# A change to a kernel

A Trainium2 kernel in raw Bass. Each change is traced through the code before it is run; then its result is given, and at the end why.

## The inputs

From the reference program:

~~~python
kernel_name = 'mk_seq_preln_d2_jaxref_r8_b31a83'
~~~

The reference program's inputs, by name, type and shape:

~~~text
L0_attn_x: float32 [16, 256, 128]
L0_attn_Wqkv: float32 [128, 384]
L0_attn_bqkv: float32 [384]
L0_attn_Wout: float32 [128, 128]
L0_attn_bout: float32 [128]
L0_ffn_wf: float32 [128, 128]
L0_ffn_uf: float32 [128, 128]
L0_ffn_bf: float32 [128]
L0_ffn_wi: float32 [128, 128]
L0_ffn_ui: float32 [128, 128]
L0_ffn_bi: float32 [128]
L0_ffn_wc: float32 [128, 128]
L0_ffn_uc: float32 [128, 128]
L0_ffn_bc: float32 [128]
L0_ffn_wo: float32 [128, 128]
L0_ffn_uo: float32 [128, 128]
L0_ffn_bo: float32 [128]
L0_ffn_in_c: float32 [128]
L1_attn_w_qkv: float32 [384, 128]
L1_attn_w_out: float32 [128, 128]
L1_ffn_Wr: float32 [128, 16]
L1_ffn_br: float32 [16]
L1_ffn_W1: float32 [16, 128, 256]
L1_ffn_b1: float32 [16, 256]
L1_ffn_W2: float32 [16, 256, 128]
L1_ffn_b2: float32 [16, 128]
~~~

## The kernel

This version passes the check below. Parts that the changes do not touch are left out, as marked.

~~~python
from contextlib import ExitStack
import concourse.bass as bass
from concourse import mybir
F32 = mybir.dt.float32
BF16 = mybir.dt.bfloat16
I32 = mybir.dt.int32
U32 = mybir.dt.uint32
ALU = mybir.AluOpType
ACT = mybir.ActivationFunctionType
AX = mybir.AxisListType
P = 128
B = 16
S = 256
D = 128
H = 16
HD = D // H
TT = S // P
EPS = 1e-5
NG = 4
SIDES = 2
SLOT = 16
WEIGHED_IN = {2: (0,), 3: (1,), 4: (2, 3), 6: (4,), 7: (5,)}
RING = 3
PARTS = 3
HALF = 2
ROWS = 64
MAX_ROW = ROWS - PARTS
PRODUCTS = 6
SCALE = HD ** -0.5
UNITS = 8
AHEAD = 5
DVE_BANK = (0, 1, 1, 1, 1, 0, 1, 1)
ROOT_STEPS = 6
TWO_ONES = 1.0 + 0x3F80 / 2 ** 23
class Signal:
    def __init__(self, nc, ctx, name, per=1):
        self.sem = ctx.enter_context(nc.semaphore(name))
        self.per = per
    def at(self, b, part=None):
        value = b * self.per + (self.per if part is None else part)
        assert not isinstance(value, int) or value > 0
        return value
    def due(self, b, part=None):
        value = b * self.per + (self.per if part is None else part)
        return not isinstance(value, int) or value > 0
def steady(eng, t):
    eng.nop(nofuse=True)
def inverse_root(t, pool, var, root, mark, b):
    y, u, v = root[:, 0, :], root[:, 1, :], root[:, 2, :]
    steady(pool, t)
    pool.tensor_scalar(v, var, EPS, None, ALU.add).then_inc(mark.sem, 1)
    pool.wait_ge(mark.sem, mark.at(b, 1))
    pool.tensor_tensor(y, v, t["power"][:, 0:TT], ALU.pow).then_inc(mark.sem, 1)
    pool.wait_ge(mark.sem, mark.at(b, 2))
    pool.tensor_tensor(u, y, y, ALU.mult).then_inc(mark.sem, 1)
    pool.wait_ge(mark.sem, mark.at(b, 3))
    pool.tensor_tensor(u, u, v, ALU.mult).then_inc(mark.sem, 1)
    pool.wait_ge(mark.sem, mark.at(b, 4))
    steady(pool, t)
    pool.tensor_scalar(u, u, -0.5, 1.5, ALU.mult, ALU.add).then_inc(mark.sem, 1)
    pool.wait_ge(mark.sem, mark.at(b, 5))
    pool.tensor_tensor(y, y, u, ALU.mult).then_inc(mark.sem, 1)
def identity(pool, t):
    pool.memset(t["power"][:, :], -0.5).then_inc(t["const_steps"].sem, 1)
    pool.memset(t["ident"][:, :], 0.0).then_inc(t["const_steps"].sem, 1)
    pool.wait_ge(t["const_steps"].sem, 2)
    pool.affine_select(out=t["ident"][:, :], in_=t["ident"][:, :], compare_op=ALU.not_equal, fill=1.0, base=0, pattern=[[-1, P]],
                       channel_multiplier=1).then_inc(t["consts"].sem, 1)
def constants(pool, t, w):
# ... lines 70 to 95 left out
def attention_and_recurrence(nc, ctx, t, out_dbg=None):
    def sb(name, shape, dt=F32):
        return ctx.enter_context(nc.sbuf_tensor(name, shape, dt))
    def sig(name, per=1):
        return Signal(nc, ctx, name, per)
    with ExitStack() as scope:
        def psum(name, cols=512):
            return scope.enter_context(nc.psum_tensor(name, [P, cols], F32))
        def tmp(name, shape, dt=F32):
            return scope.enter_context(nc.sbuf_tensor(name, shape, dt))
        X, XN2T, state, carry = t["X"], t["XN2T"], t["state"], t["carry"]
        ident, ident16 = t["ident"], t["ident16"]
# ... lines 108 to 114 left out
        stats1, mv1 = [tmp(f"stats1_{r}", [P, TT, 6]) for r in range(RING)], [tmp(f"mv1_{r}", [P, TT, 2]) for r in range(RING)]
        stats2, mv2 = [tmp(f"stats2_{r}", [P, TT, 6]) for r in range(RING)], [tmp(f"mv2_{r}", [P, TT, 2]) for r in range(RING)]
        root1, root2 = [tmp(f"root1_{r}", [P, 3, TT]) for r in range(RING)], [tmp(f"root2_{r}", [P, 3, TT]) for r in range(RING)]
        xn1 = [tmp(f"xn1_{r}", [P, TT, D]) for r in range(RING)]
        xn1T = [tmp(f"xn1T_{r}", [P, S]) for r in range(RING)]
        qk = [tmp(f"qk_{r}", [P, 2, S]) for r in range(RING)]
        part = tmp("part", [P, 2, PARTS, S], BF16)
        rest = tmp("rest", [P, 2, S])
        QS = [tmp(f"QS_{r}", [P, H // HALF, S], BF16) for r in range(RING)]
        KS = [tmp(f"KS_{r}", [P, H // HALF, S], BF16) for r in range(RING)]
        V = [tmp(f"V_{r}", [P, TT, H, 32]) for r in range(RING)]
# ... lines 126 to 130 left out
        OT = [tmp(f"OT_{r}", [P, SIDES, S]) for r in range(RING)]
# ... lines 132 to 139 left out
        p_exp = psum("p_exp", 1024)
# ... lines 141 to 143 left out
        scratch = [nc.dram_tensor(f"scratch_{r}", [2, PRODUCTS, HD, H * S], BF16).ap() for r in range(RING)]
        max_rows = nc.dram_tensor("max_rows", [PARTS, H, S], BF16).ap()
# ... lines 146 to 150 left out
        fill_set = [sig(f"stack_set{r}", 2) for r in range(RING)]
        stats_a, root_a, norm_a = sig("stats_a", 4), sig("root_a", ROOT_STEPS), sig("norm_a", 2)
        xnT_p, xnT_s = sig("xnT_p"), sig("xnT_s")
        qk_p, qk_s = sig("qk_p"), sig("qk_s", 2)
        v_p, v_s = sig("v_p"), sig("v_s")
        split = sig("split", 4)
# ... lines 157 to 174 left out
        LAST = B + 5
        PEEL = 6
        def pipeline(eng, iteration):
            rounds = (B - 2 - PEEL) // RING
            for n in range(-2, PEEL):
                iteration(n, n % RING)
            with eng.Fori(0, rounds, 1) as k:
                for c in range(RING):
                    iteration(k * RING + (PEEL + c), (PEEL + c) % RING)
            for n in range(PEEL + rounds * RING, LAST):
                iteration(n, n % RING)
        def active(n, lag):
            return not isinstance(n, int) or 0 <= n - lag < B
        def at(n, first):
            return isinstance(n, int) and n == first
        def unit_of(n, r, s):
            lag = 1 if s < UNITS - AHEAD else 0
            return n - lag, (r - lag) % RING, (s + AHEAD) % UNITS, active(n, lag)
        block = scope.enter_context(nc.Block())
        @block.sync
        def _(sp):
# ... lines 196 to 201 left out
            def iteration(n, r):
                for step in range(5):
                    for dst, src in t["w2_loads"][2 * step:2 * step + 2] if at(n, step + 1) else []:
                        sp.dma_start(dst[tuple(slice(None) for _ in dst.shape)], src).then_inc(t["w2"]["loaded"].sem, 16)
                def write_parts(b, q, step, pieces):
                    sp.wait_ge(split.sem, split.at(b, step))
                    to = scratch[q].rearrange("j s d (h t) -> j (d h) s t", t=S)
                    for side, i, lo, hi in pieces:
                        source = part[:, 1, i:i + hi - lo, :] if side else part[:, 0, i:i + 1, :].broadcast_to([P, hi - lo, S])
                        sp.dma_start(to[side][:, lo:hi, :], source).then_inc(parts_out.sem, 16)
                if active(n, -1):
                    b, q = n + 1, (r + 1) % RING
                    if stack_in.due(b - 1):
                        sp.wait_ge(stack_in.sem, stack_in.at(b - 1))
                    write_parts(b, q, 1, ((1, 0, 5, 6), (0, 0, 0, 3)))
                if active(n, 1):
                    sp.wait_ge(maxT_s.sem, maxT_s.at(n - 1))
                    sp.dma_start(max_rows.rearrange("i h t -> (i h) t"), maxT[:, :]).then_inc(maxrow_out.sem, 16)
                if active(n, -1):
                    write_parts(n + 1, (r + 1) % RING, 3, ((1, 0, 3, 5), (0, 1, 3, 5)))
                    write_parts(n + 1, (r + 1) % RING, 4, ((1, 0, 0, 3), (0, 2, 5, 6)))
                if active(n, 1):
                    b, q = n - 1, (r - 1) % RING
                    sp.wait_ge(maxrow_out.sem, maxrow_out.at(b))
                    sp.wait_ge(stack_in.sem, stack_in.at(b))
                    for u in range(HALF):
                        row = u * ROWS + MAX_ROW
                        sp.dma_start(QS[q][row:row + PARTS, :, :], max_rows[:, u * H // HALF:(u + 1) * H // HALF, :]).then_inc(maxrow_in.sem, 16)
                if active(n, -1):
                    b, q = n + 1, (r + 1) % RING
                    sp.wait_ge(parts_out.sem, parts_out.at(b))
                    if isinstance(n, int) and b < RING:
                        sp.wait_ge(fill_set[q].sem, fill_set[q].at(0))
                    if score_p.due(b - RING):
                        sp.wait_ge(score_p.sem, score_p.at(b - RING))
                    for side, stack in ((1, KS[q]), (0, QS[q])):
                        rows = scratch[q][side].rearrange("s d c -> (s d) c")
                        for u in range(HALF):
                            sp.dma_start(stack[u * ROWS:u * ROWS + PRODUCTS * HD, :, :], rows[:, u * H // HALF * S:(u + 1) * H // HALF * S])\
                                .then_inc(stack_in.sem, 16)
                if at(n, 1):
                    sp.dma_start(X[:, 20:2 * B, :], xv[:, 20:2 * B, :]).then_inc(x_in[0].sem, 16)
                    sp.dma_start(gates_w[:, :, :], t["gates_w"]).then_inc(w_in.sem, 16)
                    sp.dma_start(gates_u[:, :, :], t["gates_u"]).then_inc(w_in.sem, 16)
                    sp.dma_start(gates_b[:, :], t["gates_b"]).then_inc(w_in.sem, 16)
                    sp.dma_start(c_start[:, :], t["in_c"]).then_inc(w_in.sem, 16)
                steady(sp, t)
            pipeline(sp, iteration)
        @block.gpsimd
        def _(pool):
            identity(pool, t)
            def setup():
                pool.memset(zeros[:, :], 0.0).then_inc(setup_done.sem, 1)
                pool.wait_ge(w_in.sem, w_in.at(0))
                pool.tensor_scalar(gates_uh[:, :, :], gates_u[:, :, :], 0.5, None, ALU.mult).then_inc(setup_done.sem, 1)
                pool.tensor_scalar(gates_bh[:, :], gates_b[:, :], 0.5, None, ALU.mult).then_inc(setup_done.sem, 1)
                pool.wait_ge(setup_done.sem, 3)
                pool.tensor_scalar(state[:, :], zeros[:, :], c_start[:, 0:1], 2.0, ALU.add, ALU.mult)\
                    .then_inc(setup_done.sem, 1)
            def layer_norm(b, mv, root, dst, rt, nm):
                wide = lambda m: m.rearrange("p (i o) -> p i o", o=1).broadcast_to([P, TT, D])
                pool.wait_ge(rt.sem, rt.at(b))
                steady(pool, t)
                pool.tensor_tensor(dst[:, :, :], X[:, bass.ds(2 * b, 2), :], wide(mv[:, :, 0]), ALU.subtract).then_inc(nm.sem, 1)
                pool.wait_ge(nm.sem, nm.at(b, 1))
                pool.tensor_tensor(dst[:, :, :], dst[:, :, :], wide(root[:, 0, :]), ALU.mult).then_inc(nm.sem, 1)
            def split_max(b, q):
                pool.wait_ge(max_s.sem, max_s.at(b))
                if maxT_p.due(b - 1):
                    pool.wait_ge(maxT_p.sem, maxT_p.at(b - 1))
                hs = [maxpart[:, :, i, :] for i in range(PARTS)]
                full = negmax[q][:, :, :, :].rearrange("p i v h -> p i (v h)")
                steady(pool, t)
                pool.tensor_copy(hs[0], full).then_inc(msplit.sem, 1)
                pool.wait_ge(msplit.sem, msplit.at(b, 1))
                pool.tensor_tensor(maxrest[:, :, :], full, hs[0], ALU.subtract).then_inc(msplit.sem, 1)
                pool.wait_ge(msplit.sem, msplit.at(b, 2))
                steady(pool, t)
                pool.tensor_copy(hs[1], maxrest[:, :, :]).then_inc(msplit.sem, 1)
                pool.wait_ge(msplit.sem, msplit.at(b, 3))
                pool.tensor_tensor(hs[2], maxrest[:, :, :], hs[1], ALU.subtract).then_inc(msplit.sem, 1)
            def iteration(n, r):
                if active(n, 1):
                    split_max(n - 1, (r - 1) % RING)
                if active(n, -1):
                    b, q = n + 1, (r + 1) % RING
                    pool.wait_ge(qk_s.sem, qk_s.at(b))
                    if parts_out.due(b - 1):
                        pool.wait_ge(parts_out.sem, parts_out.at(b - 1))
                    steady(pool, t)
                    pool.tensor_copy(part[:, :, 0, :], qk[q][:, :, :]).then_inc(split.sem, 1)
                    pool.wait_ge(split.sem, split.at(b, 1))
                    pool.tensor_tensor(rest[:, :, :], qk[q][:, :, :], part[:, :, 0, :], ALU.subtract).then_inc(split.sem, 1)
                    pool.wait_ge(split.sem, split.at(b, 2))
                    steady(pool, t)
                    pool.tensor_copy(part[:, :, 1, :], rest[:, :, :]).then_inc(split.sem, 1)
                    pool.wait_ge(split.sem, split.at(b, 3))
                    pool.tensor_tensor(part[:, :, 2, :], rest[:, :, :], part[:, :, 1, :], ALU.subtract).then_inc(split.sem, 1)
                if active(n, 4):
                    b = n - 4
                    pool.wait_ge(xn2T_s.sem, xn2T_s.at(b))
                    steady(pool, t)
                    pool.tensor_copy(XN2T[:, b, :], xn2T[:, :]).then_inc(xn2T_k.sem, 1)
                if active(n, -2):
                    b, q = n + 2, (r + 2) % RING
                    pool.wait_ge(stats_a.sem, stats_a.at(b))
                    inverse_root(t, pool, mv1[q][:, :, 1], root1[q], root_a, b)
                    if xnT_p.due(b - RING):
                        pool.wait_ge(xnT_p.sem, xnT_p.at(b - RING))
                    layer_norm(b, mv1[q], root1[q], xn1[q], root_a, norm_a)
                if at(n, -2):
                    pool.wait_ge(qk_w_in.sem, qk_w_in.at(0))
                    pool.tensor_scalar(bqk_s[:, :], bqk[:, :], SCALE, None, ALU.mult).then_inc(bias_set.sem, 1)
                if at(n, 0):
                    constants(pool, t, t["w2"])
                if at(n, 3):
                    setup()
                if active(n, 2):
                    b, q = n - 2, (r - 2) % RING
                    if x1_s.due(b - RING):
                        pool.wait_ge(x1_s.sem, x1_s.at(b - RING))
                    steady(pool, t)
                    pool.tensor_tensor(xb[q][:, :, :], X[:, bass.ds(2 * b, 2), :],
                                       bo[:, :].rearrange("p (o d) -> p o d", o=1).broadcast_to([P, TT, D]), ALU.add)\
                        .then_inc(xb_s.sem, 1)
                if active(n, 3):
                    b, q = n - 3, r
                    pool.wait_ge(stats_b.sem, stats_b.at(b))
                    inverse_root(t, pool, mv2[q][:, :, 1], root2[q], root_b, b)
                    if xn2T_p.due(b - RING):
                        pool.wait_ge(xn2T_p.sem, xn2T_p.at(b - RING))
                    layer_norm(b, mv2[q], root2[q], xn2[q], root_b, norm_b)
            pipeline(pool, iteration)
        @block.vector
        def _(dve):
            def layer_stats(b, stats, mv, st, prev_norm):
                steady(dve, t)
                for i in range(TT):
                    dve.bn_stats(stats[:, i, :], X[:, 2 * b + i, :]).then_inc(st.sem, 1)
                if prev_norm.due(b - RING):
                    dve.wait_ge(prev_norm.sem, prev_norm.at(b - RING))
                for i in range(TT):
                    dve.wait_ge(st.sem, st.at(b, 1 + i))
                    steady(dve, t)
                    dve.bn_aggr(mv[:, i, :], stats[:, i, :]).then_inc(st.sem, 1)
            def row_max(b, q, u, buf):
                i, hp = u // 4, u % 4
                dve.wait_ge(max_p.sem, max_p.at(b, u + 1))
                if u == 0:
                    if msplit.due(b - RING):
                        dve.wait_ge(msplit.sem, msplit.at(b - RING))
                dve.tensor_reduce(negmax[q][:, i, :, 2 * hp:2 * hp + 2], p_dve[buf][:, :].rearrange("p (v w k) -> p v w k", v=HALF, k=S),
                                  AX.X, ALU.max, negate=True).then_inc(max_s.sem, 1)
            def step_cell(b):
                dve.wait_ge(gfi_s.sem, gfi_s.at(b))
                if at(b, 0):
                    dve.wait_ge(setup_done.sem, 4)
                dve.wait_ge(gc_s.sem, gc_s.at(b))
                dve.scalar_tensor_tensor(out=carried[:, :, :], in0=gate[:, :, :], scalar=1.0, in1=carry[:, :, :], op0=ALU.add, op1=ALU.mult)\
                    .then_inc(cell.sem, 1)
                dve.wait_ge(cell.sem, cell.at(b, 1))
                dve.scalar_tensor_tensor(out=state[:, :], in0=carried[:, 0, :], scalar=0.5, in1=carried[:, 1, :], op0=ALU.mult, op1=ALU.add)\
                    .then_inc(cell.sem, 1)
            def quotient(b, i):
                dve.wait_ge(OQ_p.sem, OQ_p.at(b, i + 1))
                if onT_p.due(b - 1):
                    dve.wait_ge(onT_p.sem, onT_p.at(b - 1))
                heads = p_dve[0][:, 0:S].rearrange("p (h c) -> p h c", c=SLOT)
                dve.reciprocal(rz[:, i, :], heads[:, :, HD]).then_inc(rz_s.sem, 1)
                dve.wait_ge(rz_s.sem, rz_s.at(b, i + 1))
                dve.tensor_tensor(on[:, i, :].rearrange("p (h d) -> p h d", d=HD), heads[:, :, 0:HD],
                                  rz[:, i, :].rearrange("p (h o) -> p h o", o=1).broadcast_to([P, H, HD]), ALU.mult)\
                    .then_inc(on_s.sem, 1)
            def iteration(n, r):
                for i in range(4):
                    if at(n, (-2, -1, 0, 2)[i]):
                        dve.wait_ge(x_in[i].sem, 16)
                if at(n, PEEL - 1):
                    dve.wait_ge(x_in[0].sem, 32)
                for s in range(8):
                    b, q, u, on_now = unit_of(n, r, s)
                    if on_now:
                        row_max(b, q, u, DVE_BANK[s])
                    if s == 0 and active(n, 5):
                        step_cell(n - 5)
                    if s in (1, 2) and active(n, 3):
                        quotient(n - 3, s - 1)
                    if s == 3 and active(n, 0):
                        dve.wait_ge(v_p.sem, v_p.at(n))
                        if pv_p.due(n - RING):
                            dve.wait_ge(pv_p.sem, pv_p.at(n - RING))
                        if isinstance(n, int) and n < RING:
                            dve.wait_ge(t["v_set"].sem, 2 * n + 2)
                        if at(n, 0):
                            dve.wait_ge(bv_in.sem, bv_in.at(0))
                        dve.tensor_tensor(V[r][:, :, :, SLOT:SLOT + HD], p_dve[0][:, 0:S].rearrange("p (i h d) -> p i h d", i=TT, d=HD),
                                          bv[:, :].rearrange("p (o h d) -> p o h d", o=1, d=HD).broadcast_to([P, TT, H, HD]), ALU.add)\
                            .then_inc(v_s.sem, 1)
                    if s == 4 and active(n, -2):
                        q = (r + 2) % RING
                        layer_stats(n + 2, stats1[q], mv1[q], stats_a, norm_a)
                    for q in range(RING):
                        if s == 5 and at(n, (-2, -1, -1)[q]):
                            dve.memset(QS[q][:, :, :].bitcast(F32), 0.0).then_inc(fill_set[q].sem, 1)
                            dve.memset(KS[q][:, :, :].bitcast(F32), TWO_ONES).then_inc(fill_set[q].sem, 1)
                            dve.memset(V[q][:, :, :, :], 0.0).then_inc(t["v_set"].sem, 1)
                            dve.wait_ge(t["v_set"].sem, 2 * q + 1)
                            dve.memset(V[q][:, :, :, SLOT + HD:SLOT + HD + 1], 1.0).then_inc(t["v_set"].sem, 1)
                    if s == 6 and active(n, 3):
                        b = n - 3
                        dve.wait_ge(proj_p.sem, proj_p.at(b))
                        dve.wait_ge(xb_s.sem, xb_s.at(b))
                        dve.tensor_tensor(X[:, bass.ds(2 * b, 2), :], p_dve[0][:, 0:S].rearrange("p (i d) -> p i d", i=TT), xb[r][:, :, :], ALU.add)\
                            .then_inc(x1_s.sem, 1)
                    if s == 7 and active(n, 3):
                        b = n - 3
                        dve.wait_ge(x1_s.sem, x1_s.at(b))
                        layer_stats(b, stats2[r], mv2[r], stats_b, norm_b)
            pipeline(dve, iteration)
        @block.scalar
        def _(act):
# ... lines 423 to 429 left out
            def later_loads():
                act.dma_start(bo[:, :], t["bout"].partition_broadcast(P)).then_inc(w_in.sem, 16)
                act.dma_start(Wout[:, :], t["Wout"]).then_inc(w_in.sem, 16)
            def iteration(n, r):
                for s in range(8):
# ... lines 435 to 451 left out
                    if s == 1 and active(n, -1):
                        b, q = n + 1, (r + 1) % RING
                        act.wait_ge(qk_p.sem, qk_p.at(b))
                        if split.due(b - RING):
                            act.wait_ge(split.sem, split.at(b - RING))
                        if at(b, 0):
                            act.wait_ge(bias_set.sem, 1)
                        for j, sc in enumerate((SCALE, 1.0)):
                            act.activation(qk[q][:, j, :], p_misc[:, j * S:(j + 1) * S], ACT.Identity,
                                           bias=(bqk_s if j == 0 else bqk)[:, j:j + 1], scale=sc).then_inc(qk_s.sem, 1)
                        if at(n, 0):
                            later_loads()
# ... lines 464 to 472 left out
                    if s == 3 and active(n, 3):
                        b = n - 3
                        act.wait_ge(onT_p.sem, onT_p.at(b))
                        if proj_p.due(b - 1):
                            act.wait_ge(proj_p.sem, proj_p.at(b - 1))
                        act.activation(onT[:, :], (p_misc if active(n, 2) else p_exp)[:, 0:S], ACT.Copy).then_inc(onT_s.sem, 1)
                    if s == 4 and active(n, 1):
                        b = n - 1
# ... lines 481 to 492 left out
                    if s == 7 and active(n, 4):
                        b = n - 4
                        act.wait_ge(gc_p.sem, gc_p.at(b))
                        act.activation(carry[:, 1, :], (p_misc if active(n, 2) else p_out)[:, 0:S], ACT.Tanh, bias=gates_b[:, 2:3]).then_inc(gc_s.sem, 1)
            def copy_out(b, q, side):
                act.wait_ge(pv_p.sem, pv_p.at(b, 4 * side + 4))
                if side == 0:
                    if OQ_p.due(b - RING):
                        act.wait_ge(OQ_p.sem, OQ_p.at(b - RING))
                act.activation(OT[q][:, side, :], p_out[:, 0:S], ACT.Copy).then_inc(OT_s.sem, 1)
            pipeline(act, iteration)
        @block.tensor
        def _(pe):
            def scores(b, q, s):
                g, kt = s // 2, s % 2
                if prob_s.due(b, s):
                    pe.wait_ge(prob_s.sem, prob_s.at(b, s))
                for w in range(2):
                    for v in range(HALF):
                        rows, h = slice(v * ROWS, (v + 1) * ROWS), 2 * g + w
                        mm = pe.matmul(p_exp[:, (2 * v + w) * S:(2 * v + w + 1) * S], KS[q][rows, h, kt * P:(kt + 1) * P], QS[q][rows, h, :],
                                       start=True, stop=True)
                mm.then_inc(score_p.sem, 1)
# ... lines 516 to 530 left out
            def maxima(b, q, u, buf):
                i, hp = u // 4, u % 4
                for w in range(2):
                    for v in range(HALF):
                        rows, h = slice(v * ROWS, v * ROWS + MAX_ROW), 2 * hp + w
                        mm = pe.matmul(p_dve[buf][:, (2 * v + w) * S:(2 * v + w + 1) * S], QS[q][rows, h, i * P:(i + 1) * P], KS[q][rows, h, :],
                                       start=True, stop=True)
                mm.then_inc(max_p.sem, 1)
            def bank_free(n, s):
                if s == 0:
                    if active(n, 4):
                        pe.wait_ge(x1_s.sem, x1_s.at(n - 4))
                    else:
                        pe.wait_ge(max_s.sem, max_s.at(n - 1, 3))
                elif s == 1:
                    pe.wait_ge(max_s.sem, max_s.at(n - 1, 5))
                elif s == 2:
                    pe.wait_ge(max_s.sem, max_s.at(n - 1, 7))
                elif s == 3:
                    if active(n, 1):
                        pe.wait_ge(max_s.sem, max_s.at(n - 1))
                elif s == 4:
                    pe.wait_ge(max_s.sem, max_s.at(n, 1))
                elif s == 5:
                    pe.wait_ge(v_s.sem, v_s.at(n))
                elif s == 6:
                    pe.wait_ge(max_s.sem, max_s.at(n, 2))
                elif s == 7:
                    pe.wait_ge(max_s.sem, max_s.at(n, 4))
            def turn(dst, src):
                for i in range(TT):
                    mm = pe.transpose(dst[:, i * P:(i + 1) * P], src[:, i, :], ident[:, :])
                return mm
            def for_act(n, r, s):
                b3, b4 = n - 3, n - 4
                if s == 0 and active(n, -1):
                    c, qc = n + 1, (r + 1) % RING
                    pe.wait_ge(norm_a.sem, norm_a.at(c))
                    if active(n, 5):
                        pe.wait_ge(gc_s.sem, gc_s.at(n - 5))
                    elif active(n, 2):
                        pe.wait_ge(maxT_s.sem, maxT_s.at(n - 2))
                    elif active(n, 0):
                        pe.wait_ge(qk_s.sem, qk_s.at(n))
                    turn(p_misc, xn1[qc]).then_inc(xnT_p.sem, 1)
                if s == 1 and active(n, -1):
                    c, qc = n + 1, (r + 1) % RING
# ... lines 578 to 583 left out
                if s == 2 and active(n, 4):
                    pe.wait_ge(norm_b.sem, norm_b.at(b4))
                    if active(n, -1):
                        pe.wait_ge(qk_s.sem, qk_s.at(n + 1))
                    elif not active(n, 3):
                        pe.wait_ge(gfi_s.sem, gfi_s.at(n - 5))
# ... lines 590 to 592 left out
                if s == 3 and active(n, 3):
# ... lines 594 to 598 left out
                    else:
                        pe.wait_ge(qk_s.sem, qk_s.at(n + 1))
                    turn(p_misc if active(n, 2) else p_exp, on).then_inc(onT_p.sem, 1)
                if s == 4 and active(n, 1):
                    pe.wait_ge(msplit.sem, msplit.at(n - 1))
# ... lines 604 to 607 left out
                    else:
                        pe.wait_ge(qk_s.sem, qk_s.at(n + 1))
                    steady(pe, t)
                    for i in range(TT):
# ... lines 612 to 659 left out
                    mm.then_inc(v_p.sem, 1)
                if s == (6 if active(n, 2) else 4) and active(n, 3):
                    pe.wait_ge(onT_s.sem, onT_s.at(b3))
                    if active(n, 0):
                        pe.wait_ge(max_s.sem, max_s.at(n, 3))
                    else:
                        pe.wait_ge(on_s.sem, on_s.at(b3))
                    if at(n, 3):
                        pe.wait_ge(w_in.sem, w_in.at(0))
                    for i in range(TT):
                        mm = pe.matmul(p_dve[0][:, i * P:(i + 1) * P], onT[:, i * P:(i + 1) * P], Wout[:, :], start=True, stop=True)
                    mm.then_inc(proj_p.sem, 1)
            def iteration(n, r):
                if at(n, -1):
                    pe.wait_ge(consts.sem, 1)
                for s in range(8):
                    if active(n, 2):
                        if s == 0:
                            pe.wait_ge(maxrow_in.sem, maxrow_in.at(n - 2))
                        scores(n - 2, (r - 2) % RING, s)
                    b, q, u, on_now = unit_of(n, r, s)
                    if on_now:
                        bank_free(n, s)
                        if u == 0:
                            pe.wait_ge(stack_in.sem, stack_in.at(b))
                            if isinstance(n, int) and n < RING:
                                pe.wait_ge(fill_set[q].sem, fill_set[q].at(0))
                        maxima(b, q, u, DVE_BANK[s])
                    if s == 0 and active(n, 3):
                        weigh(n - 3, r, 6)
                        weigh(n - 3, r, 7)
                    for u in WEIGHED_IN.get(s, ()) if active(n, 2) else ():
                        weigh(n - 2, (r - 2) % RING, u)
                    if s == 2 and not active(n, 2):
                        for_dve(n, r, s)
                        for_act(n, r, s)
                    else:
                        for_act(n, r, s)
                        for_dve(n, r, s)
            pipeline(pe, iteration)
E = 16
HID = 256
TOP = 2
TOKENS = B * S
REGION = TOKENS + P
TILES = 80
ROW = D + 2
NOWHERE = 4 * TOKENS
PAIR = 2
Z2 = 3 * D
PACK = 4
PLAN_STEPS = 19
STRIDE = REGION // P
PLACE_BITS = 10
END_BITS = 13
FIRST_PADS = 4
IDLE_TURNS = 30
FILL = 3
EXPERT = HID + 2 + 2 * D
EXPERT_ROW = EXPERT + D // 2
def linear_attention_and_routing(nc, ctx, t):
    def sig(name, per=1):
        return Signal(nc, ctx, name, per)
    with ExitStack() as scope:
        def psum(name, cols=512):
            return scope.enter_context(nc.psum_tensor(name, [P, cols], F32))
        def tmp(name, shape, dt=F32):
            return scope.enter_context(nc.sbuf_tensor(name, shape, dt))
        X, XN2T, state, ident = t["X"], t["XN2T"], t["state"], t["ident"]
# ... lines 729 to 735 left out
        mv, root = [tmp(f"mv_{r}", [P, 2 * TT, 2]) for r in range(PAIR)], [tmp(f"root_{r}", [P, 4, 2 * TT]) for r in range(PAIR)]
# ... lines 737 to 778 left out
        fill_set, bsplit = sig("fill_set", 2), sig("bsplit", 6)
# ... lines 780 to 783 left out
        def active(n, lag):
            return not isinstance(n, int) or 0 <= n - lag < B
        def at(n, first):
            return isinstance(n, int) and n == first
        def pipeline(eng, iteration, deepest):
            for n in range(B + deepest):
                iteration(n, n % PAIR)
        def plan_tiles(dve):
            n = [0]
            def then(ins):
                n[0] += 1
                ins.then_inc(plan.sem, 1)
                dve.wait_ge(plan.sem, n[0])
# ... lines 797 to 823 left out
            for j, (ahead, n_tiles) in enumerate(((1, TILES + 2), (2, TILES))):
                dve.wait_ge(row_s.sem, 2 + j)
                dve.scalar_tensor_tensor(out=tablef[:, 0, 0:n_tiles], in0=tablef[:, 0, ahead:n_tiles + ahead], scalar=float(E ** ahead),
                                         in1=tablef[:, 0, 0:n_tiles], op0=ALU.mult, op1=ALU.add).then_inc(row_s.sem, 1)
            dve.scalar_tensor_tensor(out=tablef[:, 1, 0:TILES], in0=tablef[:, 1, 1:TILES + 1], scalar=float(1 << PLACE_BITS),
                                     in1=tablef[:, 1, 0:TILES], op0=ALU.mult, op1=ALU.add).then_inc(row_s.sem, 1)
            dve.wait_ge(row_s.sem, 5)
            dve.tensor_copy(tablei[:, :, :], tablef[:, :, 0:TILES]).then_inc(table.sem, 1)
        def fill_pads(eng, q):
            eng.wait_ge(plan.sem, plan.at(0, 4))
            eng.wait_ge(fill_set.sem, fill_set.at(0))
            for pair in range(q, E // 2, 2):
                word = eng.value_load(endi[0:1, 2 * pair:2 * pair + 1], min_val=0, max_val=(TOKENS << END_BITS) + TOKENS)
                for k in range(2):
                    rows = nc.s_assert_within((word >> END_BITS * k) & ((1 << END_BITS) - 1), 0, TOKENS,
                                              skip_runtime_bounds_check_because="no expert has more rows than there are tokens")
                    place = rows + (2 * pair + k) * REGION
                    eng.dma_start(disp[bass.ds(place, P), :], w["fill"][:, :])\
                        .then_inc(pads_first.sem if pair < FIRST_PADS // 2 else pads[q].sem, 16)
        def banks_free(pe):
            pe.wait_ge(x3T_s.sem, x3T_s.at(B - 1))
            pe.wait_ge(qfT_s.sem, qfT_s.at(B - 1))
            pe.wait_ge(onT3_s.sem, onT3_s.at(B - 1))
            pe.wait_ge(x4T_s.sem, x4T_s.at(B - 1))
            pe.wait_ge(t_s.sem, t_s.at(B - 1))
            pe.wait_ge(v3_s.sem, v3_s.at(B - 1))
            pe.wait_ge(kv_s.sem, kv_s.at(B - 1))
            pe.wait_ge(o_s.sem, o_s.at(B - 1))
            pe.wait_ge(x3_s.sem, x3_s.at(B - 1))
            pe.wait_ge(t["row_s"].sem, 5)
            pe.wait_ge(pos_s.sem, pos_s.at(B - 1, 2))
        def sums_free(dve):
            dve.wait_ge(res.sem, res.at(B - 1))
# ... lines 857 to 860 left out
        def _(sp):
# ... lines 862 to 865 left out
            for dst, src in t["w3_loads"]:
                sp.dma_start(dst, src).then_inc(w["loaded3"].sem, 16)
            sp.wait_ge(fill_set.sem, fill_set.at(0))
            sp.dma_start(disp[E * REGION:E * REGION + P, :], w["fill"][:, :]).then_inc(w["loaded3"].sem, 16)
            sp.wait_ge(bsplit.sem, bsplit.at(0))
# ... lines 871 to 875 left out
        def _(pool):
# ... lines 877 to 882 left out
            for i in range(2):
                pool.memset(tiles[i][:, 0:E // 2], 0.0).then_inc(zeros_set.sem, 1)
            pool.memset(w["fill"][:, 0:D + 1], 0.0).then_inc(fill_set.sem, 1)
            pool.memset(w["fill"][:, D + 1:ROW].bitcast(I32), NOWHERE).then_inc(fill_set.sem, 1)
            pool.memset(w["bp"][:, :, :], 0.0).then_inc(bsplit.sem, 1)
            pool.memset(brp[:, :].bitcast(F32), 0.0).then_inc(br_split.sem, 1)
            pool.tensor_copy(br_parts[:, 0, :], w["br"][:, :]).then_inc(br_split.sem, 1)
            pool.wait_ge(br_split.sem, br_split.at(0, 2))
            pool.tensor_tensor(br_rest[:, :], w["br"][:, :], br_parts[:, 0, :], ALU.subtract).then_inc(br_split.sem, 1)
            pool.wait_ge(br_split.sem, br_split.at(0, 3))
            pool.tensor_copy(br_parts[:, 1, :], br_rest[:, :]).then_inc(br_split.sem, 1)
            pool.wait_ge(br_split.sem, br_split.at(0, 4))
            pool.tensor_tensor(br_rest[:, :], br_rest[:, :], br_parts[:, 1, :], ALU.subtract).then_inc(br_split.sem, 1)
            pool.wait_ge(br_split.sem, br_split.at(0, 5))
            pool.tensor_copy(br_parts[:, 2, :], br_rest[:, :]).then_inc(br_split.sem, 1)
            pool.wait_ge(w["biases_in"].sem, w["biases_in"].at(0))
            pool.tensor_copy(bparts[:, 0, :], w["b_all"][:, :]).then_inc(bsplit.sem, 1)
            pool.wait_ge(bsplit.sem, bsplit.at(0, 2))
            pool.tensor_tensor(brest[:, :], w["b_all"][:, :], bparts[:, 0, :], ALU.subtract).then_inc(bsplit.sem, 1)
            pool.wait_ge(bsplit.sem, bsplit.at(0, 3))
            pool.tensor_copy(bparts[:, 1, :], brest[:, :]).then_inc(bsplit.sem, 1)
            pool.wait_ge(bsplit.sem, bsplit.at(0, 4))
            pool.tensor_tensor(brest[:, :], brest[:, :], bparts[:, 1, :], ALU.subtract).then_inc(bsplit.sem, 1)
            pool.wait_ge(bsplit.sem, bsplit.at(0, 5))
            pool.tensor_copy(bparts[:, 2, :], brest[:, :]).then_inc(bsplit.sem, 1)
            def scatter(q, i, k):
                pool.indirect_dma_start(out=disp, out_offset=bass.IndirectOffsetOnAxis(ap=pos[q][:, i, k:k + 1], axis=0),
                                        in_=pay[q][:, k, i, :], in_offset=None).then_inc(sent[q].sem, 16)
            def root_power(m, q):
# ... lines 912 to 921 left out
                steady(pool, t)
                pool.tensor_scalar(root[q][:, 3, :], mv[q][:, :, 1], EPS, None, ALU.add).then_inc(power_s.sem, 1)
                pool.wait_ge(power_s.sem, power_s.at(m, 1))
                pool.tensor_tensor(root[q][:, 0, :], root[q][:, 3, :], t["power"][:, :], ALU.pow).then_inc(power_s.sem, 1)
            def iteration(n, r):
                o = 1 - r
                if active(n, 5):
                    b = n - 5
                    pool.wait_ge(nm4.sem, nm4.at(b))
                    steady(pool, t)
                    pool.tensor_tensor(X[:, bass.ds(2 * b, 2), :], X[:, bass.ds(2 * b, 2), :], pay[o][:, 0, :, 0:D], ALU.add)\
                        .then_inc(res.sem, 1)
                if active(n, 5) and not (isinstance(n, int) and n - 5 < PAIR):
                    b = n - 5
                    pool.wait_ge(sent[b % PAIR].sem, sent[b % PAIR].at(b // PAIR - 1))
                    steady(pool, t)
                    pool.tensor_scalar(pay[o][:, :, :, D + 1].bitcast(I32), pay[o][:, :, :, D + 1].bitcast(I32), float(PAIR * TOP * TT), None, ALU.add)\
                        .then_inc(ids_up.sem, 1)
                if active(n, 5):
                    b = n - 5
                    pool.wait_ge(pos_s.sem, pos_s.at(b))
                    if ids_up.due(b - PAIR, 1):
                        pool.wait_ge(ids_up.sem, ids_up.at(b - PAIR))
                    pool.wait_ge(gate_in.sem, gate_in.at(b))
                    pool.wait_ge(nm4.sem, nm4.at(b))
                    steady(pool, t)
                    scatter(o, 0, 0)
                root_power(n, r)
                if active(n, 5):
                    scatter(o, 0, 1)
                if active(n, 5):
                    scatter(o, 1, 0)
                if active(n, 5):
                    scatter(o, 1, 1)
# ... lines 956 to 958 left out
        def _(dve):
            def root_step(m, q, step):
# ... lines 961 to 963 left out
                if step == 0:
                    dve.wait_ge(power_s.sem, power_s.at(m))
                    dve.tensor_tensor(u, y, y, ALU.mult).then_inc(nw.sem, 1)
                else:
                    dve.wait_ge(nw.sem, nw.at(m, step))
                    if step == 1:
                        dve.scalar_tensor_tensor(out=u, in0=u, scalar=-0.5, in1=v, op0=ALU.mult, op1=ALU.mult).then_inc(nw.sem, 1)
                    elif step == 2:
                        dve.scalar_tensor_tensor(out=y, in0=u, scalar=1.5, in1=y, op0=ALU.add, op1=ALU.mult).then_inc(nw.sem, 1)
                    else:
                        dve.scalar_tensor_tensor(out=shift, in0=mv[q][:, :, 0], scalar=-1.0, in1=y, op0=ALU.mult, op1=ALU.mult).then_inc(nw.sem, 1)
            def wide(ap, shape):
                return ap.broadcast_to(shape)
            def iteration(n, r):
                o = 1 - r
                outs = p_kvo[:, :].rearrange("p (i c) -> p i c", i=TT)
                if at(n, 0):
                    dve.wait_ge(w["loaded"].sem, w["loaded"].at(0))
                    dve.tensor_scalar(uoh[:, :], w["uo"][:, :], 0.5, None, ALU.mult).then_inc(mv_set.sem, 1)
                    for q in range(PAIR):
                        dve.memset(mv[q][:, :, :], 1.0).then_inc(mv_set.sem, 1)
                    dve.wait_ge(mv_set.sem, 1 + PAIR)
                if active(n, 0):
# ... lines 987 to 990 left out
                if active(n, 2):
# ... lines 992 to 995 left out
                    qkp = p_qkv[:, :].rearrange("p (i c) -> p i c", i=TT)[:, :, 0:2 * D]
                    dve.tensor_tensor(t1[:, :, :], qkp, w["cosf"][:, :, :], ALU.mult).then_inc(t_s.sem, 1)
                if active(n, 2):
                    halves = [x.rearrange("p i (g a d) -> p i g a d", a=2, d=HD // 2)
# ... lines 1000 to 1239 left out
            def turn(dst, src):
                for i in range(TT):
                    mm = pe.transpose(dst[:, i * P:(i + 1) * P], src[:, i, 0:P], ident[:, :])
                return mm
# ... lines 1244 to 1362 left out
def experts(nc, ctx, scope, t, banks, before):
    def sig(name, per=1):
        return Signal(nc, ctx, name, per)
    def tmp(name, shape, dt=F32):
        return scope.enter_context(nc.sbuf_tensor(name, shape, dt))
    w, X, ident, disp, back = t["w2"], t["X"], t["ident"], t["disp"], t["back"]
    count = t["count"]
    R3 = 8
    NP = TILES // 2
# ... lines 1372 to 1378 left out
    NB = 4
# ... lines 1380 to 1387 left out
    def pipeline(eng, step, deepest=2):
        for k in range(2):
            for r in range(R3):
                step(k * R3 + r, k, r)
        with eng.Fori(2, NP // R3, 1) as k:
            for r in range(R3):
                step(k * R3 + r, k, r)
        for r in range(deepest):
            step(None, NP // R3, r)
    def behind(i, k, r, lag):
        last = i is None
        i = NP + r if last else i
        if isinstance(i, int) and (i < lag or i - lag >= NP):
            return []
        return [(i - lag, (r - lag) % R3, k if r >= lag else k - 1)]
    def experts_of(eng, held, j, r):
        if r % 2 == 0 or not held:
            held["step"], held["word"] = r, eng.value_load(tablei[0:1, 0, bass.ds(2 * j, 1)], min_val=0, max_val=E ** PACK - 1)
        return [(held["word"] >> 4 * (2 * (r - held["step"]) + h)) & (E - 1) for h in range(2)]
    def expert_pool(pool):
        def step(i, k, r):
            if i is None:
                return
            pool.wait_ge(y_s.sem, y_s.at(i))
            steady(pool, t)
            for h in range(2):
                pool.indirect_dma_start(out=back, out_offset=bass.IndirectOffsetOnAxis(ap=rows[r][:, h, D + 1:ROW].bitcast(U32), axis=0), in_=y[r][:, h, :],
                                        in_offset=None, bounds_check=TOP * TOKENS - 1, oob_is_err=False).then_inc(yout[r].sem, 16)
        pipeline(pool, step)
# ... lines 1417 to 1475 left out
        def turned(i, k, r):
            if i is not None:
                act.wait_ge(x_p.sem, x_p.at(i))
                if hid_p.due(i - R3):
                    act.wait_ge(hid_p.sem, hid_p.at(i - R3))
                act.activation(xT[r][:, :], p_x[r % 2][:, 0:2 * P], ACT.Copy).then_inc(x_s.sem, 1)
        def hidden(i, k, r):
            for j, q, _ in behind(i, k, r, 1):
                act.wait_ge(hid_p.sem, hid_p.at(j))
                act.wait_ge(w_s.sem, w_s.at(j))
                if y_p.due(j - R3):
                    act.wait_ge(y_p.sem, y_p.at(j - R3))
                for h in range(2):
                    for c in range(2):
                        done = act.activation(hid[q][:, h, c, :], p_hid[q % 2][:, (2 * h + c) * P:(2 * h + c + 1) * P], ACT.Gelu,
                                              bias=own[q][:, h, HID + c:HID + c + 1])
                done.then_inc(hid_s.sem, 1)
        def step(i, k, r):
            if isinstance(i, int) and i <= FILL:
                hidden(i, k, r)
                turned(i, k, r)
            else:
                turned(i, k, r)
                hidden(i, k, r)
# ... lines 1500 to 1504 left out
        for _ in range(IDLE_TURNS):
            pe.matmul(p_x[1][:, 0:P], ident[:, :], ident[:, :], start=True, stop=True)
        def turn(i, k, r):
            if i is not None:
                pe.wait_ge(rows_in[r].sem, rows_in[r].at(k))
                if x_s.due(i - 2):
                    pe.wait_ge(x_s.sem, x_s.at(i - 2))
                for h in range(2):
                    mm = pe.transpose(p_x[r % 2][:, h * P:(h + 1) * P], rows[r][:, h, 0:D], ident[:, :])
                mm.then_inc(x_p.sem, 1)
        def hidden(i, k, r):
            for j, q, _ in behind(i, k, r, 1):
                pe.wait_ge(x_s.sem, x_s.at(j))
                pe.wait_ge(w_s.sem, w_s.at(j))
                if hid_s.due(j - 2):
                    pe.wait_ge(hid_s.sem, hid_s.at(j - 2))
                for h in range(2):
                    for c in range(2):
                        mm = pe.matmul(p_hid[q % 2][:, (2 * h + c) * P:(2 * h + c + 1) * P], own[q][:, h, c * P:(c + 1) * P],
                                       xT[q][:, h * P:(h + 1) * P], start=True, stop=True)
                mm.then_inc(hid_p.sem, 1)
        def outputs(i, k, r):
            for j, q, _ in behind(i, k, r, 2):
                if y_s.due(j - 4):
                    pe.wait_ge(y_s.sem, y_s.at(j - 4))
                pe.wait_ge(hid_s.sem, hid_s.at(j))
                for h in range(2):
                    dst = p_y[q % 4][:, h * D:(h + 1) * D]
                    pe.matmul(dst, w["ones16"][:, :], own_b2[q][:, h, :], start=True, stop=False)
                    for c in range(2):
                        first = HID + 2 + c * D
                        mm = pe.matmul(dst, hid[q][:, h, c, :], own[q][:, h, first:first + D], start=False, stop=(c == 1))
                mm.then_inc(y_p.sem, 1)
        def step(i, k, r):
            if isinstance(i, int) and i <= FILL:
                hidden(i, k, r)
                outputs(i, k, r)
                turn(i, k, r)
            else:
                turn(i, k, r)
                hidden(i, k, r)
                outputs(i, k, r)
        pipeline(pe, step)
    return dict(pool=expert_pool, sp=expert_sp, dve=expert_dve, act=expert_act, pe=expert_pe)
def program(nc, x, Wqkv, bqk, bv, Wout, bout, gates_w, gates_u, gates_b, in_c, wo, uo, bo, Wqkv2, Wout2, Wr, br, W1, W2, b2, cosf, sinf, out):
    with ExitStack() as ctx:
        def sb(name, shape, dt=F32):
            return ctx.enter_context(nc.sbuf_tensor(name, shape, dt))
        t = dict(x_dram=x, Wqkv=Wqkv, bqk=bqk, bv=bv, Wout=Wout, bout=bout, gates_w=gates_w, gates_u=gates_u, gates_b=gates_b,
                 in_c=in_c, out=out)
        t["X"], t["XN2T"], t["state"] = sb("X", [P, 2 * B, D]), sb("XN2T", [P, B, S]), sb("carry", [P, 2, S])
        t["carry"] = carry = t["state"]
        t["state"] = carry[:, 0, :]
        t["ident"], t["ident16"] = sb("ident", [P, P]), sb("ident16", [P, P], BF16)
        t["disp"] = nc.dram_tensor("disp", [E * REGION + P, ROW], F32).ap()
        t["back"] = nc.dram_tensor("back", [TOP * TOKENS, D], F32).ap()
# ... lines 1561 to 1564 left out
                           before=sb("before", [P, P], BF16), ones16=sb("ones16", [P, P], BF16), iota_e=sb("iota_e", [P, E]),
# ... lines 1566 to 1582 left out
def kernel(**inputs):
# ... lines 1584 to 1613 left out
    for name, a in laid.items():
        a = np.ascontiguousarray(a)
        arrays[f"in_{name}_dram"] = a
        args.append(nc.dram_tensor(f"in_{name}_dram", a.shape, mybir.dt.from_np(a.dtype), kind="ExternalInput").ap())
    args.append(nc.dram_tensor("out_dram", (TOKENS, D), F32, kind="ExternalOutput").ap())
# ... lines 1619 to 1622 left out
~~~

## The check

Each version is built for the chip and then run in the instruction-level simulator with its race detector on. The run must end, and the outputs must be finite and agree with the reference within bounds. A version can fail by a data race, a semaphore race, a deadlock, NaN or inf, wrong values, a read of memory that it has not written, or a refusal by the build. The simulator fills memory that was never written with NaN and refuses most reads of bytes that still belong to an earlier tile. The race detector takes semaphore waits and drains, with what follows from them, as order. Queue order serves between TensorE's matmuls and transposes, except in the row-tile case below; on another engine it does not order a compute instruction's write after an earlier compute instruction's read, whatever the distance. It also counts as data races, when nothing orders them, two engines on one PSUM bank and 32-partition quadrant, reads included; two matmuls from different row tiles of one tiling mode into one bank and quadrant; and two Pool instructions in which different Q7 cores both read or both write the same 16 partitions, the cores being counted from each operand's start partition. A wait on an engine's compute instruction covers its earlier compute instructions. Most reads of SBUF or PSUM bytes last written under another tensor's name are refused, padding included.

## Change 1, to the kernel above

~~~diff
--- before.py
+++ after.py
@@ -31,6 +31,7 @@
 AHEAD = 5
 DVE_BANK = (0, 1, 1, 1, 1, 0, 1, 1)
 ROOT_STEPS = 6
+IDLE_IN_FILL = {-1: 14}
 TWO_ONES = 1.0 + 0x3F80 / 2 ** 23
 class Signal:
     def __init__(self, nc, ctx, name, per=1):
@@ -45,12 +46,26 @@
         return not isinstance(value, int) or value > 0
 def steady(eng, t):
     eng.nop(nofuse=True)
-def inverse_root(t, pool, var, root, mark, b):
-    y, u, v = root[:, 0, :], root[:, 1, :], root[:, 2, :]
+def root_begun(t, pool, var, root, mark, b):
+    y, v = root[:, 0, :], root[:, 2, :]
     steady(pool, t)
     pool.tensor_scalar(v, var, EPS, None, ALU.add).then_inc(mark.sem, 1)
     pool.wait_ge(mark.sem, mark.at(b, 1))
     pool.tensor_tensor(y, v, t["power"][:, 0:TT], ALU.pow).then_inc(mark.sem, 1)
+def normalized_by_vector(dve, X, mv, root, dst, mark, norm, b):
+    y, u, v = root[:, 0, :], root[:, 1, :], root[:, 2, :]
+    dve.wait_ge(mark.sem, mark.at(b, 2))
+    dve.tensor_tensor(u, y, y, ALU.mult).then_inc(mark.sem, 1)
+    dve.wait_ge(mark.sem, mark.at(b, 3))
+    dve.scalar_tensor_tensor(out=u, in0=u, scalar=-0.5, in1=v, op0=ALU.mult, op1=ALU.mult).then_inc(mark.sem, 1)
+    dve.wait_ge(mark.sem, mark.at(b, 4))
+    dve.scalar_tensor_tensor(out=y, in0=u, scalar=1.5, in1=y, op0=ALU.add, op1=ALU.mult).then_inc(mark.sem, 2)
+    dve.wait_ge(mark.sem, mark.at(b))
+    for i in range(TT):
+        dve.tensor_scalar(dst[:, i, :], X[:, 2 * b + i, :], mv[:, i, 0:1], root[:, 0, i:i + 1], ALU.subtract, ALU.mult).then_inc(norm.sem, 1)
+def inverse_root(t, pool, var, root, mark, b):
+    y, u, v = root[:, 0, :], root[:, 1, :], root[:, 2, :]
+    root_begun(t, pool, var, root, mark, b)
     pool.wait_ge(mark.sem, mark.at(b, 2))
     pool.tensor_tensor(u, y, y, ALU.mult).then_inc(mark.sem, 1)
     pool.wait_ge(mark.sem, mark.at(b, 3))
@@ -283,7 +298,7 @@
             def iteration(n, r):
                 if active(n, 1):
                     split_max(n - 1, (r - 1) % RING)
-                if active(n, -1):
+                if active(n, -1) and not at(n, -1):
                     b, q = n + 1, (r + 1) % RING
                     pool.wait_ge(qk_s.sem, qk_s.at(b))
                     if parts_out.due(b - 1):
@@ -305,10 +320,11 @@
                 if active(n, -2):
                     b, q = n + 2, (r + 2) % RING
                     pool.wait_ge(stats_a.sem, stats_a.at(b))
-                    inverse_root(t, pool, mv1[q][:, :, 1], root1[q], root_a, b)
+                    (root_begun if at(b, 0) else inverse_root)(t, pool, mv1[q][:, :, 1], root1[q], root_a, b)
                     if xnT_p.due(b - RING):
                         pool.wait_ge(xnT_p.sem, xnT_p.at(b - RING))
-                    layer_norm(b, mv1[q], root1[q], xn1[q], root_a, norm_a)
+                    if not at(b, 0):
+                        layer_norm(b, mv1[q], root1[q], xn1[q], root_a, norm_a)
                 if at(n, -2):
                     pool.wait_ge(qk_w_in.sem, qk_w_in.at(0))
                     pool.tensor_scalar(bqk_s[:, :], bqk[:, :], SCALE, None, ALU.mult).then_inc(bias_set.sem, 1)
@@ -352,6 +368,15 @@
                         dve.wait_ge(msplit.sem, msplit.at(b - RING))
                 dve.tensor_reduce(negmax[q][:, i, :, 2 * hp:2 * hp + 2], p_dve[buf][:, :].rearrange("p (v w k) -> p v w k", v=HALF, k=S),
                                   AX.X, ALU.max, negate=True).then_inc(max_s.sem, 1)
+            def first_split():
+                dve.wait_ge(qk_s.sem, qk_s.at(0))
+                dve.tensor_copy(part[:, :, 0, :], qk[0][:, :, :]).then_inc(split.sem, 1)
+                dve.wait_ge(split.sem, split.at(0, 1))
+                dve.tensor_tensor(rest[:, :, :], qk[0][:, :, :], part[:, :, 0, :], ALU.subtract).then_inc(split.sem, 1)
+                dve.wait_ge(split.sem, split.at(0, 2))
+                dve.tensor_copy(part[:, :, 1, :], rest[:, :, :]).then_inc(split.sem, 1)
+                dve.wait_ge(split.sem, split.at(0, 3))
+                dve.tensor_tensor(part[:, :, 2, :], rest[:, :, :], part[:, :, 1, :], ALU.subtract).then_inc(split.sem, 1)
             def step_cell(b):
                 dve.wait_ge(gfi_s.sem, gfi_s.at(b))
                 if at(b, 0):
@@ -400,9 +425,15 @@
                     if s == 4 and active(n, -2):
                         q = (r + 2) % RING
                         layer_stats(n + 2, stats1[q], mv1[q], stats_a, norm_a)
+                        if at(n, -2):
+                            dve.memset(QS[0][:, :, :].bitcast(F32), 0.0).then_inc(fill_set[0].sem, 1)
+                            normalized_by_vector(dve, X, mv1[0], root1[0], xn1[0], root_a, norm_a, 0)
+                        if at(n, -1):
+                            first_split()
                     for q in range(RING):
                         if s == 5 and at(n, (-2, -1, -1)[q]):
-                            dve.memset(QS[q][:, :, :].bitcast(F32), 0.0).then_inc(fill_set[q].sem, 1)
+                            if q:
+                                dve.memset(QS[q][:, :, :].bitcast(F32), 0.0).then_inc(fill_set[q].sem, 1)
                             dve.memset(KS[q][:, :, :].bitcast(F32), TWO_ONES).then_inc(fill_set[q].sem, 1)
                             dve.memset(V[q][:, :, :, :], 0.0).then_inc(t["v_set"].sem, 1)
                             dve.wait_ge(t["v_set"].sem, 2 * q + 1)
@@ -672,6 +703,8 @@
             def iteration(n, r):
                 if at(n, -1):
                     pe.wait_ge(consts.sem, 1)
+                for _ in range(IDLE_IN_FILL.get(n, 0) if isinstance(n, int) else 0):
+                    pe.matmul(p_exp[:, 0:P], ident[:, :], ident[:, :], start=True, stop=True)
                 for s in range(8):
                     if active(n, 2):
                         if s == 0:
@@ -680,6 +713,9 @@
                     b, q, u, on_now = unit_of(n, r, s)
                     if on_now:
                         bank_free(n, s)
+                        if at(b, 0) and u == 0:
+                            for _ in range(IDLE_IN_FILL[-1]):
+                                pe.matmul(p_exp[:, 0:P], ident[:, :], ident[:, :], start=True, stop=True)
                         if u == 0:
                             pe.wait_ge(stack_in.sem, stack_in.at(b))
                             if isinstance(n, int) and n < RING:
~~~

### Trace

1. The diff, hunk by hunk.
 - `IDLE_IN_FILL = {-1: 14}`: a new constant.
 - `inverse_root` is cut in two. `root_begun` holds the first two Pool steps. `normalized_by_vector` does the rest and the normalization on Vector, touching `root1[0]`, `mv1[0]`, `X`, `xn1[0]`, and semaphores `root_a` (per 6) and `norm_a` (per 2).
 - Pool `iteration`: the split of batch 0 (n = -1) goes, with its waits. At b = 0 only `root_begun` runs, without `layer_norm`.
 - Vector gets `first_split` (`part`, `rest`, `qk[0]`, semaphores `qk_s`, `split`), an earlier memset of `QS[0]`, and the normalization call at n = -2.
 - The s == 5 fill skips `QS[0]`.
 - TensorE gets 14 matmuls into `p_exp[:, 0:P]` at n = -1 and 14 more at b = 0, u = 0.

2. Count of `root_a` for batch 0. Pool adds 1 for v and 1 for y, making 2. Vector waits `mark.at(b, 2)` = 2, then increments to 3, waits 3, increments to 4, waits 4, and the last step uses `.then_inc(mark.sem, 2)`, making 6. It waits `mark.at(b)` = 6. Batch 1 starts from 6, as `at(1, 1)` = 7 needs. An increment of 2 on a compute instruction is unusual. The Trainium skill's overview says compute semaphores step by 1, in contrast to 16 for DMA. Nothing printed shows a refusal of 2, so a small build risk stays.

3. Can Pool's increments for batch 1 mix with Vector's for batch 0? At n = -1 Pool first waits `stats_a.at(1)` = 8. The eighth `stats_a` increment comes from `layer_stats(1, ...)` in Vector's n = -1, s = 4. Vector reaches that only after its own `dve.wait_ge(mark.sem, mark.at(b))` for 6. Pool's seventh increment therefore follows the sixth on every schedule. `norm_a` works the same way: Vector's two `tensor_scalar` increments precede the bn_aggr whose count Pool waits on, and a wait on that instruction covers the earlier ones. Pool's `nm.at(1, 1)` = 3 can be met only by its own subtract.

4. Data on that path. Vector reads v and y of `root1[0]` after count 2, both Pool writes being complete. `mv1[0]` was written by Vector's bn_aggr; Pool waited `stats_a` = 4 before counting `root_a`, so Vector's wait on 2 also orders those writes. u is written, then read after 3, then rewritten in place, then read after 4. The second write of u follows the first under that wait. y is rewritten after 4, while the reader of the old y (u = y*y) was complete at 3. The final scalar read is after 6. `X[:, 0:2, :]` was waited for by `x_in[0]` at n = -2.

5. Operands: `mv[:, i, 0:1]` and `root[:, 0, i:i + 1]` are `[P, 1]`, both F32, so they share a dtype as the Vector engine requires. All operands start at partition 0. The arithmetic is u = (y² · -0.5) · v, y = (u + 1.5) · y, then (x - mean) · y. That is the former Newton step and norm.

6. Reuse of these buffers. `mv1[0]` is next written at n = 1 (b = 3) after `prev_norm.at(0)` = 2, which Vector's normalization increments. `root1[0]` is rewritten by Pool at b = 3 after `stats_a.at(3)` = 16, which is later on the Vector queue and so covers Vector's reads. `xn1[0]` is rewritten by Pool after `xnT_p.at(0)`. That count follows TensorE's transposes, which waited `norm_a.at(0)` = 2, ordering the write too. `X` rows 0 and 1 are rewritten at n = 3 by Vector, well after its wait on `norm_a` = 2.

7. Does the move block at n = -2? Vector does `layer_stats(0)`, the `QS[0]` memset, then waits `root_a` = 2. Pool at n = -2 has nothing before the `stats_a` wait: `active(-2, -1)` gives batch -1, false. `identity` depends only on Pool. Pool then continues to `bqk_s`, waiting for a weight DMA. No wait returns to Vector, so the chain ends.

8. Does `first_split` block? Vector at n = -1, s = 4 waits `qk_s.at(0)` = 2. ScalarE needs `qk_p` = 1 and `bias_set` = 1. TensorE needs `norm_a` = 2 (done at n = -2), the transposed copy by ScalarE, and `consts` = 1. Pool's `bias_set` increment comes in n = -2, and no longer follows Pool's own Newton step. At n = -1, `unit_of` gives batch -2 for s = 0 to 2 and -1 for s = 3 to 7, all inactive, so TensorE asks nothing of `max_s`. Pool's batch 1 statistics are issued by Vector before `first_split`. The s == 5 fills of `QS[1]`, `QS[2]` and all of V wait behind it, yet their printed consumers are at n >= 0. Parts of ScalarE's `iteration` and of `for_act` are left out; no printed line closes a cycle.

9. Split data. Vector writes `part[:, :, 0]` (count 1), `rest` (2), `part[:, :, 1]` (3), `part[:, :, 2]` (4), each after the wait for the previous count. SP waits 1, 3 and 4. Piece `(1, 0, 3, 5)` reads parts 0 and 1 after 3, and `(1, 0, 0, 3)` reads parts 0 to 2 after 4. All are covered.

10. The lost Pool order: what did the removed block give later Pool work? Pool's batch 1 split at n = 0 waits `qk_s.at(1)` and then `parts_out.at(0)`. The DMAs of step 4 were issued after SP saw `split` = 4, so their completion puts Vector's write of `part` and its last read of `rest` before Pool's writes. Pool's increment to 5 also follows 4. `qk[0]` is rewritten by ScalarE at b = 3 after `split.at(0)` = 4. The removed `qk_s.at(0)` wait guarded only the removed reads as printed; `constants` is left out, and its inputs are not guessed.

11. `fill_set[0]` (per 2): the `QS[0]` memset gives 1, and KS at s == 5 gives 2. The `if q:` prevents a third. SP at n = -1 and TensorE at n = 0 wait `at(0)` = 2, so neither can pass on the early half. For q = 1 and 2 both memsets remain at n = -1. `QS[0]` has no earlier accessor in the printed lines.

12. The idle matmuls. At n = -1 they follow `pe.wait_ge(consts.sem, 1)`, so `ident` is complete. The second set occurs where b = 0 and u = 0: s = 3 has u = (3 + 5) % 8 = 0, lag 0, n = 0. It runs once; in the Fori body b is not an int and `at` is false. Output is 128 fp32 columns, one bank of `p_exp`, with `start=True, stop=True`.

13. Who else uses that bank then? Scores start at n = 2, and their ScalarE readers wait `score_p`, which covers earlier TensorE work. The printed `(p_misc if active(n, 2) else p_exp)` for `onT` needs `active(n, 3)`, so it picks `p_exp` only at the tail. TensorE against TensorE is served by queue order. The idle matmuls use all 128 rows while scores use 64-row tiles, hence not two row tiles of one mode. Scores also use `start=True`, so no idle sum survives. ScalarE lines 435 to 451 are left out, and the seen lines show no early use.

14. Weighing. Buffers are unchanged in size, results are equal up to rounding, and no cycle or unordered pair appears. The riskiest new access is Vector's shared use of `root_a` and `root1[0]` with Pool; `pool.wait_ge(stats_a.sem, stats_a.at(b))` for b = 1, behind Vector's wait for 6, closes it. Remaining doubt lies in the increment of 2 and in left-out lines. The forecast is a pass.

Verdict before the run: it passes the check (chance of passing: 84 in 100).

### Result

The version passed the check.

## Why change 1 passed

A near version deadlocked:

~~~text
DeadlockException: Deadlock detected!
simulate(): machine quiescent with 12 timeline(s) still parked — deadlock:
  Core 0: PL waits for an instruction of its own.
  The program has branches, so an instruction said to be still to come may never run.
  Core 0: PL is stuck at I-492 (TensorTensor, kernel.py:54): root_a (Sem125) is 6 and must be >= 7. PL I-492 (TensorTensor, kernel.py:54) would add 1, but PL is stuck at it; 70 more instructions would add to it.
[cut]
~~~

From that version to this one:

~~~diff
--- before.py
+++ after.py
@@ -60,6 +60,6 @@
     dve.scalar_tensor_tensor(out=u, in0=u, scalar=-0.5, in1=v, op0=ALU.mult, op1=ALU.mult).then_inc(mark.sem, 1)
     dve.wait_ge(mark.sem, mark.at(b, 4))
-    dve.scalar_tensor_tensor(out=y, in0=u, scalar=1.5, in1=y, op0=ALU.add, op1=ALU.mult).then_inc(mark.sem, 1)
-    dve.wait_ge(mark.sem, mark.at(b, 5))
+    dve.scalar_tensor_tensor(out=y, in0=u, scalar=1.5, in1=y, op0=ALU.add, op1=ALU.mult).then_inc(mark.sem, 2)
+    dve.wait_ge(mark.sem, mark.at(b))
     for i in range(TT):
         dve.tensor_scalar(dst[:, i, :], X[:, 2 * b + i, :], mv[:, i, 0:1], root[:, 0, i:i + 1], ALU.subtract, ALU.mult).then_inc(norm.sem, 1)
~~~

The weak place is the count of `root_a`, declared `sig("root_a", ROOT_STEPS)` with `ROOT_STEPS = 6`. `at(b, part)` adds b * 6, so every batch must add exactly six.

Pool's `inverse_root` adds six by single steps. For batch 0 the chain is now two Pool steps in `root_begun` and three Vector steps, because `normalized_by_vector` does the four remaining old steps in three, the -0.5 and 1.5 being folded into the two `scalar_tensor_tensor` steps. The line that keeps the count right is `op0=ALU.add, op1=ALU.mult).then_inc(mark.sem, 2)`: 2 + 1 + 1 + 2 = 6. The wait `dve.wait_ge(mark.sem, mark.at(b))` asks for the same 6.

The near version added 1 there and waited `mark.at(b, 5)`, so batch 0 ended at 5 and Vector went on. In batch 1 Pool's `tensor_scalar` raised the semaphore to 6. Pool then waited `mark.at(b, 1)` = 7 before the `ALU.pow` step, which is the step that would have added the seventh. The message says this: I-492, a TensorTensor, with `root_a` 6 and 7 needed, where "PL waits for an instruction of its own".

The deciding rule, that each batch adds exactly `per`, comes from the code's `Signal` arithmetic; the message confirms it.

The trace in hindsight. Step 2 decided it: it recounted 2 + 1 + 1 + 2 = 6 and tied it to batch 1's wait for 7. Step 3 added that Pool cannot start batch 1 before Vector has seen 6.

Step 8 is false in "all of V wait behind it": the tuple `(-2, -1, -1)[q]` fills `V[0]` at n = -2, before `first_split`. Only `V[1]` and `V[2]` come after it. The conclusion stands.

The pass settles step 2's doubt about the increment of 2 for the build and the simulator only; on the chip it is not run. Steps 8, 10 and 13 leaned partly on left-out lines of `for_act`, `constants` and ScalarE's `iteration`; the pass closes those doubts as far as the check reaches.

To carry over. When one batch's chain of semaphore steps is moved to another engine and steps are fused, add up its increments and compare the sum with the per-batch count that the next batch's waits assume.
